# A change to a kernel

A Trainium2 kernel in raw Bass. Each change is traced through the code before it is run; then its result is given, and at the end why.

## The inputs

From the reference program:

~~~python
kernel_name = 'mk_hybrid_d1_jaxref_r4_cbfbf7'
_drawn_inputs = setup_inputs
def setup_inputs(seed: int=0):
    np.random.seed(seed)
    _w = jnp.asarray
    def _L0_attn_a_setup():
        import jax, jax.numpy as jnp
        import numpy as np
        D_MODEL = 256
        N_HEAD = 16
        SEQ = 512
        BATCH = 2
        key = jax.random.key(seed)
        x = jax.random.normal(key, (BATCH, SEQ, D_MODEL), dtype=jnp.float32)
        return {'x': x}
    _L0_attn_a_in = _L0_attn_a_setup()
    def _L0_attn_b_setup():
        import jax, jax.numpy as jnp
        import numpy as np
        B, S, D = (4, 512, 256)
        GAMMA = 1.0
        key = jax.random.key(seed)
        ks = jax.random.split(key, 9)
        scale = 1.0 / np.sqrt(D)
        return {'x': jax.random.normal(ks[0], (B, S, D), dtype=jnp.float32), 'Wq': jax.random.normal(ks[1], (D, D), dtype=jnp.float32) * scale, 'bq': jax.random.normal(ks[2], (D,), dtype=jnp.float32) * 0.01, 'Wk': jax.random.normal(ks[3], (D, D), dtype=jnp.float32) * scale, 'bk': jax.random.normal(ks[4], (D,), dtype=jnp.float32) * 0.01, 'Wv': jax.random.normal(ks[5], (D, D), dtype=jnp.float32) * scale, 'bv': jax.random.normal(ks[6], (D,), dtype=jnp.float32) * 0.01, 'Wo': jax.random.normal(ks[7], (D, D), dtype=jnp.float32) * scale, 'bo': jax.random.normal(ks[8], (D,), dtype=jnp.float32) * 0.01}
    _L0_attn_b_in = _L0_attn_b_setup()
    def _L0_ffn_setup():
        import jax, jax.numpy as jnp
        import numpy as np
        B, T, D, F_FF, E, K = (8, 512, 256, 1024, 8, 2)
        key = jax.random.key(seed)
        ks = jax.random.split(key, 6)
        s = 1.0 / np.sqrt(D)
        return {'x': jax.random.normal(ks[0], (B, T, D), jnp.float32), 'Wr': jax.random.normal(ks[1], (D, E), jnp.float32) * s, 'W1': jax.random.normal(ks[2], (E, D, F_FF), jnp.float32) * s, 'b1': jax.random.normal(ks[3], (E, F_FF), jnp.float32) * 0.01, 'W2': jax.random.normal(ks[4], (E, F_FF, D), jnp.float32) * (1.0 / np.sqrt(F_FF)), 'b2': jax.random.normal(ks[5], (E, D), jnp.float32) * 0.01}
    _L0_ffn_in = _L0_ffn_setup()
    _d = {'L0_attn_a_x': _L0_attn_a_in['x'], 'L0_attn_b_Wq': _L0_attn_b_in['Wq'], 'L0_attn_b_bq': _L0_attn_b_in['bq'], 'L0_attn_b_Wk': _L0_attn_b_in['Wk'], 'L0_attn_b_bk': _L0_attn_b_in['bk'], 'L0_attn_b_Wv': _L0_attn_b_in['Wv'], 'L0_attn_b_bv': _L0_attn_b_in['bv'], 'L0_attn_b_Wo': _L0_attn_b_in['Wo'], 'L0_attn_b_bo': _L0_attn_b_in['bo'], 'L0_ffn_Wr': _L0_ffn_in['Wr'], 'L0_ffn_W1': _L0_ffn_in['W1'], 'L0_ffn_b1': _L0_ffn_in['b1'], 'L0_ffn_W2': _L0_ffn_in['W2'], 'L0_ffn_b2': _L0_ffn_in['b2']}
    _x0 = _d['L0_attn_a_x']
    _d['L0_attn_a_x'] = jax.random.normal(jax.random.fold_in(jax.random.key(seed), 1), (2, 2048, 256), dtype=_x0.dtype)
    del _x0
    return _d
def setup_inputs(seed=0):
    import zlib
    import numpy as np
    out = dict(_drawn_inputs(seed))
    spreads = {}
    factors = {'L0_attn_b_bv': 7.633, 'L0_attn_b_bo': 8.0, 'L0_ffn_b1': 8.0, 'L0_ffn_b2': 6.736}
    for name, (base, spread) in spreads.items():
        noise = np.random.default_rng([zlib.crc32(name.encode()), seed]).standard_normal(out[name].shape)
        drawn = base * np.exp(spread * noise) if base else spread * noise
        out[name] = jnp.asarray(drawn.astype(out[name].dtype))
    for name, factor in factors.items():
        out[name] = (out[name] * factor).astype(out[name].dtype)
    return out
~~~

## The kernel

This version passes the check below. Parts that the changes do not touch are left out, as marked.

~~~python
from contextlib import ExitStack
import numpy as np
import concourse.bass as bass
from concourse import mybir
F32 = mybir.dt.float32
F32R = mybir.dt.float32r
F16 = mybir.dt.float16
U32 = mybir.dt.uint32
I32 = mybir.dt.int32
ALU = mybir.AluOpType
ACT = mybir.ActivationFunctionType
AX = mybir.AxisListType
P = 128
EPS = 1e-5
NB, S, D = 2, 2048, 256
TILES = S // P
CHUNK = 512
CHUNKS = S // CHUNK
# ... lines 19 to 23 left out
E, F = 8, 1024
FT = F // P
TOPK = 2
class Program:
    def __init__(self, nc, ctx, args):
# ... lines 29 to 38 left out
        self.stats = sb("stats", [P, TILES, 6], F32)
# ... lines 40 to 45 left out
    def sb(self, ctx):
        return lambda name, shape, dt: ctx.enter_context(self.nc.sbuf_tensor(name, shape, dt))
    def ps(self, ctx):
        return lambda name, shape, dt: ctx.enter_context(self.nc.psum_tensor(name, shape, dt))
# ... lines 50 to 57 left out
class Norm:
    CHAIN = 11
    def __init__(self, pr, st, b):
        self.pr, self.b = pr, b
        self.s_stats, self.s_aggr, self.s_chain = pr.sems(st, f"stats{b}", f"aggr{b}", f"newton{b}")
    def stats(self, dve, t):
        dve.bn_stats(self.pr.stats[:, t, :], self.pr.x[:, self.b * TILES + t, :]).then_inc(self.s_stats, 1)
    def rest(self, dve):
        pr, b = self.pr, self.b
        for t in range(TILES):
            dve.wait_ge(self.s_stats, t + 1)
            dve.bn_aggr(pr.mv[:, b, t, :], pr.stats[:, t, :]).then_inc(self.s_aggr, 1)
        dve.wait_ge(self.s_aggr, TILES)
        v, y, a, c = pr.vare[:], pr.rstd[:, b, :], pr.newton[:, 0, :], pr.newton[:, 1, :]
        dve.tensor_scalar(v, pr.mv[:, b, :, 1], EPS, None, ALU.add).then_inc(self.s_chain, 1)
        dve.wait_ge(self.s_chain, 1)
        dve.tensor_scalar(y.bitcast(I32), v.bitcast(I32), -0.5, float(0x5F3759DF), ALU.mult, ALU.add)\
           .then_inc(self.s_chain, 1)
        for i in range(3):
            dve.wait_ge(self.s_chain, 3 * i + 2)
            dve.scalar_tensor_tensor(out=a, in0=v, scalar=-0.5, in1=y, op0=ALU.mult, op1=ALU.mult).then_inc(self.s_chain, 1)
            dve.wait_ge(self.s_chain, 3 * i + 3)
            dve.tensor_tensor(c, a, y, ALU.mult).then_inc(self.s_chain, 1)
            dve.wait_ge(self.s_chain, 3 * i + 4)
            dve.scalar_tensor_tensor(out=y, in0=c, scalar=1.5, in1=y, op0=ALU.add, op1=ALU.mult).then_inc(self.s_chain, 1)
        dve.wait_ge(self.s_chain, self.CHAIN)
    def whole(self, dve):
        for t in range(TILES):
            self.stats(dve, t)
        self.rest(dve)
def setup(pr):
    nc = pr.nc
    s_x, s_w, s_zero, s_made, s_turned = pr.sems("setup", "x", "w", "zero", "made", "turned")
# ... lines 91 to 125 left out
def head_attention(pr, b):
    nc, x = pr.nc, pr.x
    st = f"a{b}"
    with ExitStack() as ctx:
# ... lines 130 to 143 left out
        turned = scores[:].bitcast(F16)
        heads_out = ps(f"{st}_out", [P, 2, CHUNK], F32)
        norm = Norm(pr, st, b) if b == 0 else None
# ... lines 147 to 151 left out
        steps, group_end = [], []
        for c in range(CHUNKS):
            for g in range(GROUPS):
                for kt in range(TPC * (c + 1)):
                    steps.append((c, g, kt))
                group_end.append(len(steps))
        masked = []
        for n, (c, g, kt) in enumerate(steps):
            if kt >= TPC * c:
                masked += [2 * n, 2 * n + 1]
        masks_by = [sum(1 for u in masked if u <= i) for i in range(2 * len(steps))]
# ... lines 163 to 165 left out
        with nc.Block() as block:
            @block.vector
            def _(dve):
                dve.memset(fixed[:].bitcast(F32), 0.0).then_inc(s_zero, 1)
                if norm is not None:
                    norm.whole(dve)
                for t in range(TILES + 2):
# ... lines 173 to 181 left out
                    if t >= 2:
# ... lines 183 to 187 left out
                        src = turned[:, 3 + u % 3, :].rearrange("p (r n) -> p r n", r=PAIRS)
                        dve.tensor_copy(view[0:64, :, 0, :], src[0:64]).then_inc(s_efix, 1)
                        dve.tensor_copy(view[64:128, :, 1, :], src[64:128]).then_inc(s_efix, 1)
                for i, (c, g) in enumerate((c, g) for c in range(CHUNKS) for g in range(GROUPS)):
# ... lines 192 to 204 left out
                    if i == 4:
                        next_norm.whole(dve)
            @block.scalar
            def _(act):
                for t in range(TILES + 2):
# ... lines 210 to 217 left out
                    if t >= 2:
                        u = t - 2
                        act.wait_ge(s_tmov, u + 1)
                        act.activation(moving[:, :, u * P:(u + 1) * P],
                                       turned[:, u % 3, :].rearrange("p (r n) -> p r n", r=PAIRS), ACT.Copy).then_inc(s_emov, 1)
                for n, (c, g, kt) in enumerate(steps):
# ... lines 224 to 245 left out
            def _(pe):
                for t in range(TILES):
# ... lines 248 to 253 left out
                    for split, bank, turned_tile in ((split_m, t % 3, s_tmov), (split_f, 3 + t % 3, s_tfix)):
                        for r in range(PAIRS):
                            mm = pe.transpose(turned[:, bank, r * P:(r + 1) * P],
# ... lines 257 to 264 left out
                def products(n):
                    c, g, kt = steps[n]
# ... lines 267 to 282 left out
                for n, (c, g, kt) in enumerate(steps):
# ... lines 284 to 288 left out
                            pe.wait_ge(s_exp, u - SR + 1)
                        for h in range(2):
                            head = 4 * g + 2 * a + h
                            mm = pe.matmul(scores[:, 2 * (u % SR) + h, 0:w], fixed[:, head, kt * P:(kt + 1) * P],
                                           moving[:, head // 2, q0:q0 + w], start=True, stop=True)
                        mm.then_inc(s_scores, 1)
                    if n >= 1:
                        products(n - 1)
                    if turned_groups < len(group_end) and n == group_end[turned_groups] + 2:
                        turn_out(turned_groups)
                        turned_groups += 1
                products(len(steps) - 1)
                for i in range(turned_groups, len(group_end)):
                    turn_out(i)
class NormedColumns:
    RING = 4
    def __init__(self, pr, st, sb, banks):
        self.pr, self.banks = pr, banks
        self.xn = sb(f"{st}_xn", [P, self.RING, D], F32)
        self.hi = sb(f"{st}_xhi", [P, KD, S], F32R)
        self.lo = sb(f"{st}_xlo", [P, KD, S], F32R)
        self.s_xn, self.s_turn, self.s_hi, self.s_lo = pr.sems(st, "xn", "turn", "xhi", "xlo")
    def bank(self, use):
        return self.banks[use % len(self.banks)].rearrange("p (k n) -> p k n", k=KD)
    def norm(self, dve, use, b, pair):
        if use >= self.RING // 2:
            dve.wait_ge(self.s_turn, use - self.RING // 2 + 1)
        for i in range(2):
            t = 2 * pair + i
            dve.tensor_scalar(self.xn[:, (2 * use + i) % self.RING, :], self.pr.x[:, b * TILES + t, :],
                              self.pr.mv[:, b, t, 0:1], self.pr.rstd[:, b, t:t + 1], ALU.subtract, ALU.mult)\
               .then_inc(self.s_xn, 1)
    def turn(self, pe, use):
        n = len(self.banks)
        if use >= n:
            pe.wait_ge(self.s_lo, use - n + 1)
        pe.wait_ge(self.s_xn, 2 * use + 2)
        for i in range(2):
            for k in range(KD):
                mm = pe.transpose(self.bank(use)[:, k, i * P:(i + 1) * P],
                                  self.xn[:, (2 * use + i) % self.RING, k * P:(k + 1) * P], self.pr.ident[:])
        mm.then_inc(self.s_turn, 1)
    def high(self, act, use, pair):
        act.wait_ge(self.s_turn, use + 1)
        act.activation(self.hi[:, :, 2 * P * pair:2 * P * (pair + 1)], self.bank(use), ACT.Copy).then_inc(self.s_hi, 1)
    def low(self, dve, use, pair):
        dve.wait_ge(self.s_hi, use + 1)
        cols = slice(2 * P * pair, 2 * P * (pair + 1))
        dve.tensor_tensor(self.lo[:, :, cols], self.bank(use), self.hi[:, :, cols].bitcast(F32), ALU.subtract)\
           .then_inc(self.s_lo, 1)
def split_product(pe, out, fixed_hi, fixed_lo, moving_hi, moving_lo, first, last):
    pe.matmul(out, fixed_hi, moving_hi, start=first, stop=False)
    pe.matmul(out, fixed_hi, moving_lo, start=False, stop=False)
    return pe.matmul(out, fixed_lo, moving_hi, start=False, stop=last)
def add_columns(pr, st, turn_bank, b=0):
    s_turned, s_added = pr.sems(st, "result_turned", "result_added")
    def tensor(pe, c, half, result, s_result):
        n = c * (TPC // 2) + half
        pe.wait_ge(s_result, KD * (c + 1))
        if n >= 1:
            pe.wait_ge(s_added, n)
        for t in range(2):
            for k in range(KD):
                q = (2 * half + t) * P
                mm = pe.transpose(turn_bank[:, (t * KD + k) * P:(t * KD + k + 1) * P], result[:, k, q:q + P], pr.ident[:])
        mm.then_inc(s_turned, 1)
    def vector(dve, c, half):
        n = c * (TPC // 2) + half
        dve.wait_ge(s_turned, n + 1)
        xv = pr.x[:, b * TILES + c * TPC + 2 * half:b * TILES + c * TPC + 2 * half + 2, :]
        dve.tensor_tensor(xv, xv, turn_bank[:].rearrange("p (t d) -> p t d", t=2), ALU.add).then_inc(s_added, 1)
    return tensor, vector, s_turned, s_added
def mixture(pr, layer):
    nc = pr.nc
    st = f"f{layer}"
    with ExitStack() as ctx:
        sb, ps = pr.sb(ctx), pr.ps(ctx)
        raw1 = sb(f"{st}_raw1", [P, TOPK, KD, F], F32)
        raw2 = sb(f"{st}_raw2", [P, TOPK, FT, D], F32)
        w1h = sb(f"{st}_w1h", [P, TOPK, KD, F], F32R)
# ... lines 369 to 375 stand in the diff
        ysb = sb(f"{st}_y", [P, KD, CHUNK], F32)
        xp = sb(f"{st}_xp", [P, 4, D], F32)
        BR = TOPK * (FT + KD)
        brow = sb(f"{st}_brow", [BR, P], F32)
        bcol = sb(f"{st}_bcol", [P, NB, BR], F32)
        b2w = sb(f"{st}_b2w", [P, NB, 2, KD], F32)
        pooled = sb(f"{st}_pooled", [P, KD], F32)
        logits = sb(f"{st}_logits", [1, E], F32)
        best = sb(f"{st}_best", [1, 8], F32)
        best_i = sb(f"{st}_best_i", [1, NB, 8], U32)
        gate = sb(f"{st}_gate", [1, 8], F32)
        gates = sb(f"{st}_gates", [P, NB, TOPK], F32)
        hps = ps(f"{st}_h", [P, 2, CHUNK], F32)
        yps = ps(f"{st}_ypsum", [P, 2 * KD, CHUNK], F32)
        misc = ps(f"{st}_misc", [P, CHUNK], F32)
        side = ps(f"{st}_side", [P, CHUNK], F32)
        cols = NormedColumns(pr, st, sb, [side[:]])
        norms = {b: Norm(pr, st, b) for b in range(NB)}
        (s_xp, s_sum, s_pooled, s_logit, s_logits, s_best, s_besti, s_diff, s_tanh, s_gate, s_spread, s_gates,
         s_b2w, s_bturn, s_bcol) = pr.sems(
            st, "xp", "sum", "pooled", "logit", "logits", "best", "besti", "diff", "tanh", "gate", "spread", "gates",
            "b2w", "bturn", "bcol")
        s_braw, s_wh, s_wl, s_h, s_gelu, s_hh, s_hl, s_used, s_y = pr.sems(
            st, "braw", "wh", "wl", "h", "gelu", "hh", "hl", "used", "y")
        s_raw = pr.sems(st, "raw1_0", "raw2_0", "raw1_1", "raw2_1")
        add_tensor, add_vector, s_rturned, s_added = add_columns(pr, st, misc)
        CS = TOPK * FT
        BS = CHUNKS * CS
        steps = [(q, c, e, j) for q in range(NB) for c in range(CHUNKS) for e in range(TOPK) for j in range(FT)]
        WP = 16
        def part(i):
            e, w, k = i // 8, (i % 8) // 4, i % 4
            if w == 0:
                views = [m[:, e, :, 256 * k:256 * k + 256] for m in (raw1, w1h, w1l)]
# ... lines 410 to 415 stand in the diff
            c, a = divmod(at, CS)
            last_batch = q == NB - 1
            if not (last_batch and c == CHUNKS - 1):
                first = {7: 0, 10: 1}
                pair = lambda i: (q, 2 * (c + 1) + i) if c < CHUNKS - 1 else (q + 1, i)
                for f, i in first.items():
# ... lines 422 to 450 stand in the diff
            def _(sp):
                for q in range(NB):
                    sp.wait_ge(s_besti, q + 1)
                    for e in range(TOPK):
                        n = sp.value_load(best_i[0:1, q, e:e + 1], min_val=0, max_val=E - 1)
                        if q >= 1:
                            sp.wait_ge(s_wl, WP * (q - 1) + 8 * e + 4)
                        sp.dma_start(raw1[:, e], pr.W1[bass.ds(n, 1)].rearrange("o (k p) f -> p (o k) f", p=P)).then_inc(s_raw[2 * e], 16)
                        if q >= 1:
                            sp.wait_ge(s_bturn, q)
                        sp.dma_start(brow[FT * e:FT * e + FT, :], pr.b1[bass.ds(n, 1)].rearrange("o (j p) -> (o j) p", p=P)).then_inc(s_braw, 16)
                        o = TOPK * FT + KD * e
                        sp.dma_start(brow[o:o + KD, :], pr.b2[bass.ds(n, 1)].rearrange("o (k p) -> (o k) p", p=P)).then_inc(s_braw, 16)
                        if q >= 1:
                            sp.wait_ge(s_wl, WP * (q - 1) + 8 * e + 8)
                        sp.dma_start(raw2[:, e], pr.W2[bass.ds(n, 1)].rearrange("o (j p) d -> p (o j) d", p=P)).then_inc(s_raw[2 * e + 1], 16)
            @block.tensor
            def _(pe):
                use = [0]
                def do(kind, what):
                    if kind == "turn":
                        if use[0] == 0:
                            pe.wait_ge(s_logits, 1)
                        cols.turn(pe, use[0])
                        use[0] += 1
                    elif kind == "sum":
                        q, t = what
                        pe.wait_ge(s_xp, TILES * q + t + 1)
                        if t == 0 and q >= 1:
                            pe.wait_ge(cols.s_lo, use[0])
                        for k in range(KD):
# ... lines 482 to 498 stand in the diff
                def up(n):
                    q, c, e, j = steps[n]
                    if c == 0:
                        pe.wait_ge(s_wl, WP * q + 8 * e + j // 2 + 1)
                    if e == 0 and j == 0:
                        pe.wait_ge(cols.s_lo, (TILES // 2) * q + 2 * (c + 1))
                    if n >= 2:
                        pe.wait_ge(s_gelu, n - 1)
                    for k in range(KD):
                        mm = split_product(pe, hps[:, n % 2, :], w1h[:, e, k, j * P:(j + 1) * P], w1l[:, e, k, j * P:(j + 1) * P],
                                           cols.hi[:, k, c * CHUNK:(c + 1) * CHUNK], cols.lo[:, k, c * CHUNK:(c + 1) * CHUNK],
                                           k == 0, k == KD - 1)
                    mm.then_inc(s_h, 1)
                def down(n):
                    q, c, e, j = steps[n]
                    chunk = CHUNKS * q + c
                    if c == 0:
                        pe.wait_ge(s_wl, WP * q + 8 * e + 4 + j // 2 + 1)
                    if e == 0 and j == 0 and chunk >= 2:
                        pe.wait_ge(s_y, KD * (chunk - 1))
                    pe.wait_ge(s_hl, n + 1)
                    for k in range(KD):
                        mm = split_product(pe, yps[:, KD * (chunk % 2) + k, :], w2h[:, e, j, k * P:(k + 1) * P],
                                           w2l[:, e, j, k * P:(k + 1) * P], hh[:, n % HR, :], hl[:, n % HR, :],
                                           e == 0 and j == 0, e == TOPK - 1 and j == FT - 1)
# ... lines 524 to 534 stand in the diff
                    if n < len(steps):
                        for work in beside(n):
                            do(*work)
                for half in range(2):
                    add_tensor(pe, NB * CHUNKS - 1, half, ysb, s_y)
            @block.scalar
            def _(act):
                use = [0]
                def do(kind, what):
                    if kind == "turn":
                        cols.high(act, use[0], what[1])
                        use[0] += 1
                    elif kind == "route":
                        act.wait_ge(s_diff, what + 1)
                        act.activation(gate[0:1, 2:3], gate[0:1, 0:1], ACT.Tanh, scale=0.5).then_inc(s_tanh, 1)
                        act.activation(gate[0:1, 3:4], gate[0:1, 0:1], ACT.Tanh, scale=-0.5).then_inc(s_tanh, 1)
                    elif kind == "weights":
                        q, i = what
                        arrived, (raw, hi, lo) = part(i)
                        act.wait_ge(arrived, 16 * (q + 1))
                        if q >= 1:
                            last = (q - 1) * BS + (CHUNKS - 1) * CS + FT * (i // 8 + 1)
                            act.wait_ge(s_h if i % 8 < 4 else s_used, last)
                        act.activation(hi, raw, ACT.Copy).then_inc(s_wh, 1)
                for work in before:
                    do(*work)
                for n, (q, c, e, j) in enumerate(steps):
                    if c == 0 and e == 0 and j == 0:
                        act.wait_ge(s_bcol, q + 1)
                    act.wait_ge(s_h, n + 1)
                    if n >= HR:
                        act.wait_ge(s_hl, n - HR + 1)
                    act.activation(gel[:, n % HR, :], hps[:, n % 2, :], ACT.Gelu, bias=bcol[:, q, FT * e + j:FT * e + j + 1])\
                       .then_inc(s_gelu, 1)
                    for work in beside(n):
                        do(*work)
            @block.vector
            def _(dve):
                normed, lows = [0], [0]
                def do(kind, what):
                    if kind == "norm":
                        q, pair = what
                        cols.norm(dve, normed[0], q, pair)
# ... lines 578 to 600 stand in the diff
                        dve.max(best[:], logits[:]).then_inc(s_best, 1)
# ... lines 602 to 611 stand in the diff
                        q = what
                        dve.wait_ge(s_bturn, q + 1)
                        dve.tensor_copy(bcol[:, q, :], side[:, 0:BR]).then_inc(s_bcol, 1)
                        dve.wait_ge(s_bcol, q + 1)
                        dve.wait_ge(s_gates, q + 1)
                        o = TOPK * FT
                        dve.tensor_scalar(b2w[:, q, 0, :], bcol[:, q, o:o + KD], gates[:, q, 0:1], None, ALU.mult).then_inc(s_b2w, 1)
                        dve.wait_ge(s_b2w, 2 * q + 1)
                        dve.scalar_tensor_tensor(out=b2w[:, q, 1, :], in0=bcol[:, q, o + KD:o + 2 * KD], scalar=gates[:, q, 1:2],
                                                 in1=b2w[:, q, 0, :], op0=ALU.mult, op1=ALU.add).then_inc(s_b2w, 1)
                    elif kind == "weights":
                        q, i = what
                        arrived, (raw, hi, lo) = part(i)
                        dve.wait_ge(s_wh, WP * q + i + 1)
                        dve.tensor_tensor(lo, raw, hi.bitcast(F32), ALU.subtract).then_inc(s_wl, 1)
                def result(chunk):
                    q = chunk // CHUNKS
                    dve.wait_ge(s_used, (chunk + 1) * CS)
                    dve.wait_ge(s_b2w, 2 * (q + 1))
                    if chunk >= 1:
                        dve.wait_ge(s_rturned, (TPC // 2) * chunk)
                    for k in range(KD):
                        dve.tensor_scalar(ysb[:, k, :], yps[:, KD * (chunk % 2) + k, :], b2w[:, q, 1, k:k + 1], None, ALU.add)\
                           .then_inc(s_y, 1)
                for work in before:
                    do(*work)
                for n, (q, c, e, j) in enumerate(steps):
                    dve.wait_ge(s_gelu, n + 1)
                    if n >= HR:
                        dve.wait_ge(s_used, n - HR + 1)
                    dve.tensor_scalar(hh[:, n % HR, :], gel[:, n % HR, :], gates[:, q, e:e + 1], None, ALU.mult).then_inc(s_hh, 1)
                    dve.wait_ge(s_hh, n + 1)
# ... lines 644 to 653 stand in the diff
                for half in range(2):
                    add_vector(dve, NB * CHUNKS - 1, half)
class DistanceWeights:
    def __init__(self, pr, ctx):
        nc = pr.nc
        sb = pr.sb(ctx)
        self.hi, self.lo = {}, {}
        for name in ("q", "k", "vo"):
            self.hi[name] = sb(f"w{name}_hi", [P, KD, D], F32R)
            self.lo[name] = sb(f"w{name}_lo", [P, KD, D], F32R)
        s_w, s_vturn, s_vcol, s_vo, s_bvo, s_vo32, s_hi, s_lo, s_bias = pr.sems(
            "dw", "w", "vturn", "vcol", "vo", "bvo", "vo32", "hi", "lo", "bias")
        with ExitStack() as tmp:
            tsb, ps = pr.sb(tmp), pr.ps(tmp)
            raw = {n: tsb(f"w{n}_raw", [P, KD, D], F32) for n in ("q", "k", "v", "o", "vo")}
            vcol = tsb("wv_turned", [P, KD, D], F32)
            turn = ps("dw_turn", [P, KD, D], F32)
            prod = ps("dw_prod", [P, KD, D], F32)
            bias = ps("dw_bias", [P, KD], F32)
            block = tmp.enter_context(nc.Block())
            @block.sync
            def _(sp):
                for n, w in (("v", pr.Wv), ("o", pr.Wo), ("q", pr.Wq), ("k", pr.Wk)):
                    sp.dma_start(raw[n][:], w.rearrange("(k p) n -> p k n", p=P)).then_inc(s_w, 16)
            @block.tensor
            def _(pe):
                pe.wait_ge(s_w, 64)
                for r in range(KD):
                    for k in range(KD):
                        mm = pe.transpose(turn[:, k, r * P:(r + 1) * P], raw["v"][:, r, k * P:(k + 1) * P], pr.ident[:])
                mm.then_inc(s_vturn, 1)
                pe.wait_ge(s_vcol, 1)
                for r in range(KD):
                    for k in range(KD):
                        mm = pe.matmul(prod[:, r, :], vcol[:, k, r * P:(r + 1) * P], raw["o"][:, k, :],
                                       start=(k == 0), stop=(k == KD - 1))
                mm.then_inc(s_vo, 1)
                for m in range(KD):
                    for k in range(KD):
                        mm = pe.matmul(bias[:, m:m + 1], raw["o"][:, k, m * P:(m + 1) * P], pr.bias_b[:, 2, k:k + 1],
                                       start=(k == 0), stop=(k == KD - 1))
                mm.then_inc(s_bvo, 1)
            @block.vector
            def _(dve):
                dve.wait_ge(s_vturn, 1)
                dve.tensor_copy(vcol[:], turn[:]).then_inc(s_vcol, 1)
                dve.wait_ge(s_vo, 1)
                dve.tensor_copy(raw["vo"][:], prod[:]).then_inc(s_vo32, 1)
                dve.wait_ge(s_vo32, 1)
                dve.wait_ge(s_w, 64)
                for n in ("q", "k", "vo"):
                    dve.tensor_copy(self.hi[n][:], raw[n][:]).then_inc(s_hi, 1)
                for i, n in enumerate(("q", "k", "vo")):
                    dve.wait_ge(s_hi, i + 1)
                    dve.tensor_tensor(self.lo[n][:], raw[n][:], self.hi[n][:].bitcast(F32), ALU.subtract).then_inc(s_lo, 1)
                dve.wait_ge(s_bvo, 1)
                dve.tensor_tensor(pr.bvo[:], bias[:], pr.bias_b[:, 3, :], ALU.add).then_inc(s_bias, 1)
def distance_weights(pr, ctx):
    return DistanceWeights(pr, ctx)
def distance_attention(pr, b, w):
    nc = pr.nc
    st = f"b{b}"
    with ExitStack() as ctx:
        sb, ps = pr.sb(ctx), pr.ps(ctx)
        hi = {n: sb(f"{st}_{n}hi", [P, KD, S], F32R) for n in "qk"}
        lo = {n: sb(f"{st}_{n}lo", [P, KD, S], F32R) for n in "qk"}
        vhi = sb(f"{st}_vhi", [P, TILES, D], F32R)
        vlo = sb(f"{st}_vlo", [P, TILES, D], F32R)
        qsq = sb(f"{st}_qsq", [P, S], F32)
        nksq = sb(f"{st}_nksq", [P, TILES], F32)
        banks = ps(f"{st}_banks", [P, 3, CHUNK], F32)
        outs = ps(f"{st}_outs", [P, 2 * KD, CHUNK], F32)
        misc = ps(f"{st}_misc", [P, CHUNK], F32)
        with ExitStack() as part:
            psb = pr.sb(part)
            cols = NormedColumns(pr, st, psb, [banks[:, i, :] for i in range(3)])
            qk32 = psb(f"{st}_qk32", [P, 2, KD, CHUNK], F32)
            square = psb(f"{st}_square", [P, 2, KD, CHUNK], F32)
            s_v, s_vhi, s_vlo, s_p, s_p32, s_phi, s_plo, s_sq, s_len, s_lenc = pr.sems(
                st, "v", "vhi", "vlo", "p", "p32", "phi", "plo", "sq", "len", "lenc")
            tasks = [(n, c) for n in "kq" for c in range(CHUNKS)]
            with nc.Block() as block:
                @block.tensor
                def _(pe):
                    for u in range(TILES // 2):
                        cols.turn(pe, u)
# ... lines 740 to 804 left out
                def _(dve):
                    for u in range(TILES // 2 + 1):
                        if u < TILES // 2:
                            cols.norm(dve, u, b, u)
                        if u >= 1:
                            cols.low(dve, u - 1, u - 1)
# ... lines 811 to 833 left out
        with ExitStack() as part:
# ... lines 835 to 846 left out
            add_tensor, add_vector, s_rturned, s_added = add_columns(pr, st, misc, b)
            next_norm = Norm(pr, st, 1 - b)
            steps = [(c, kt) for c in range(CHUNKS) for kt in range(TILES)]
            def summed(n):
                return (TILES - 1) * (n // TILES) + max(n % TILES, 1)
            with nc.Block() as block:
                @block.tensor
                def _(pe):
                    def scores(n):
                        c, kt = steps[n]
# ... lines 857 to 863 left out
                    def values(n):
                        c, kt = steps[n]
# ... lines 866 to 879 left out
                    LAG = 3
                    for n in range(len(steps) + LAG):
                        if n < len(steps):
                            scores(n)
                        if n >= LAG:
                            values(n - LAG)
                        c, at = divmod(n, TILES)
                        if 1 <= c < CHUNKS and at == 3:
                            denominator(c - 1)
                        if 1 <= c < CHUNKS and at in (7, 9):
                            add_tensor(pe, c - 1, (at - 7) // 2, ysb, s_y)
# ... lines 891 to 894 left out
                def _(act):
# ... lines 896 to 901 left out
                    for n, (c, kt) in enumerate(steps):
# ... lines 903 to 909 left out
                    second(len(steps) - 1)
                @block.gpsimd
                def _(pool):
                    done = 0
                    for n, (c, kt) in enumerate(steps):
# ... lines 915 to 927 left out
                def _(dve):
# ... lines 929 to 948 left out
                    for n in range(len(steps) + 1):
                        if n < len(steps):
                            c, kt = steps[n]
# ... lines 952 to 959 left out
                        c, at = divmod(n, TILES)
                        if 8 <= n < 8 + TILES:
                            next_norm.stats(dve, n - 8)
                        if n == 8 + TILES:
                            next_norm.rest(dve)
                        if 1 <= c < CHUNKS and at == 4:
                            result(c - 1)
                        if 1 <= c < CHUNKS and at in (7, 9):
                            add_vector(dve, c - 1, (at - 7) // 2)
                    result(CHUNKS - 1)
                    for half in range(2):
                        add_vector(dve, CHUNKS - 1, half)
# ... lines 972 to 998 left out
def kernel(**inputs):
# ... lines 1000 to 1003 left out
    for name in _INS:
        a = np.ascontiguousarray(inputs[name])
        arrays[f"in_{name}"] = a
        args.append(nc.dram_tensor(f"in_{name}", a.shape, mybir.dt.from_np(a.dtype), kind="ExternalInput").ap())
    args.append(nc.dram_tensor("out_0", (NB, S, D), F32, kind="ExternalOutput").ap())
# ... lines 1009 to 1011 left out
~~~

## The check

Each version is built for the chip and then run in the instruction-level simulator with its race detector on. The run must end, and the outputs must be finite and agree with the reference within bounds. A version can fail by a data race, a semaphore race, a deadlock, NaN or inf, wrong values, a read of memory that it has not written, or a refusal by the build. The simulator fills memory that was never written with NaN and refuses most reads of bytes that still belong to an earlier tile.

## Change 1, to the kernel above

~~~diff
--- before.py
+++ after.py
@@ -369,7 +369,7 @@
         w1l = sb(f"{st}_w1l", [P, TOPK, KD, F], F32R)
         w2h = sb(f"{st}_w2h", [P, TOPK, FT, D], F32R)
         w2l = sb(f"{st}_w2l", [P, TOPK, FT, D], F32R)
-        HR = 3
+        HR, LAG = 4, 3
         gel = sb(f"{st}_gelu", [P, HR, CHUNK], F32)
         hh = sb(f"{st}_hh", [P, HR, CHUNK], F32R)
         hl = sb(f"{st}_hl", [P, HR, CHUNK], F32R)
@@ -410,6 +410,7 @@
             else:
                 views = [m[:, e, 2 * k:2 * k + 2, :] for m in (raw2, w2h, w2l)]
             return s_raw[2 * e + w], views
+        sums = (29, 30, 31, 32, 33, 34)
         def beside(n):
             q, at = divmod(n, BS)
             work = []
@@ -422,29 +423,33 @@
                     if f <= a <= f + 2:
                         work.append((("norm", "turn", "low")[a - f], pair(i)))
             if not last_batch:
-                if 29 <= at <= 36:
-                    work += [("sum", (q + 1, 2 * (at - 29))), ("sum", (q + 1, 2 * (at - 29) + 1))]
-                if at == 37:
-                    work.append(("route", q + 1))
-                if at == 44:
-                    work.append(("gates", q + 1))
-                if at == 47:
-                    work.append(("biases", q + 1))
+                if at < 16:
+                    work.append(("stats", (1, at)))
+                if at == 16:
+                    work.append(("norms", 1))
+                if at in sums:
+                    work += [("xp", (q + 1, t)) for t in range(3 * sums.index(at), min(3 * sums.index(at) + 3, TILES))]
+                if at - 1 in sums:
+                    work += [("sum", (q + 1, t)) for t in range(3 * sums.index(at - 1), min(3 * sums.index(at - 1) + 3, TILES))]
+                work += [(kind, q + 1) for kind, when in
+                         (("pool", 37), ("logits", 38), ("route", 39), ("gate", 41), ("spread", 42), ("gates", 43),
+                          ("turn_biases", 45), ("biases", 46)) if at == when]
                 if 56 <= at:
                     work.append(("weights", (q + 1, at - 56)))
-                if at == 20:
-                    work.append(("norms", 1))
             else:
-                if at == 20:
+                if at < 16:
+                    work.append(("stats", (0, at)))
+                if at == 16:
                     work.append(("norms", 0))
             if at < 8:
                 work.append(("weights", (q, 8 + at)))
             return work
         before = []
         for t in range(TILES):
-            before.append(("sum", (0, t)))
-        before += [("route", 0), ("norm", (0, 0)), ("norm", (0, 1)), ("turn", (0, 0)), ("low", (0, 0)),
-                   ("turn", (0, 1)), ("low", (0, 1)), ("gates", 0), ("biases", 0)]
+            before += [("xp", (0, t)), ("sum", (0, t))]
+        before += [("pool", 0), ("logits", 0), ("route", 0), ("norm", (0, 0)), ("norm", (0, 1)), ("turn", (0, 0)),
+                   ("low", (0, 0)), ("turn", (0, 1)), ("low", (0, 1)), ("gate", 0), ("spread", 0), ("gates", 0),
+                   ("turn_biases", 0), ("biases", 0)]
         before += [("weights", (0, i)) for i in range(8)]
         with nc.Block() as block:
             @block.sync
@@ -482,17 +487,17 @@
                             mm = pe.matmul(side[:, k:k + 1], xp[:, t % 4, k * P:(k + 1) * P], pr.ones[:, 0:1],
                                            start=(t == 0 and k == 0), stop=(t == TILES - 1), skip_group_check=True)
                         mm.then_inc(s_sum, 1)
-                    elif kind == "route":
+                    elif kind == "logits":
                         pe.wait_ge(s_pooled, what + 1)
                         for k in range(KD):
                             mm = pe.matmul(side[0:1, 0:E], pooled[:, k:k + 1], pr.wr[:, k, :], start=(k == 0), stop=(k == KD - 1))
                         mm.then_inc(s_logit, 1)
-                    elif kind == "gates":
+                    elif kind == "spread":
                         pe.wait_ge(s_gate, what + 1)
                         pe.wait_ge(cols.s_lo, use[0])
                         pe.wait_ge(s_logits, what + 1)
                         pe.matmul(side[:, 0:TOPK], pr.ones[0:1, :], gate[0:1, 4:4 + TOPK], start=True, stop=True).then_inc(s_spread, 1)
-                    elif kind == "biases":
+                    elif kind == "turn_biases":
                         pe.wait_ge(s_braw, 4 * 16 * (what + 1))
                         pe.wait_ge(s_gates, what + 1)
                         pe.transpose(side[:, 0:BR], brow[:], pr.ident[0:BR, 0:BR]).then_inc(s_bturn, 1)
@@ -524,11 +529,11 @@
                     mm.then_inc(s_used, 1)
                 for work in before:
                     do(*work)
-                for n in range(len(steps) + 2):
+                for n in range(len(steps) + LAG):
                     if n < len(steps):
                         up(n)
-                    if n >= 2:
-                        down(n - 2)
+                    if n >= LAG:
+                        down(n - LAG)
                     chunk, at = divmod(n, CS)
                     if 1 <= chunk < NB * CHUNKS and at in (4, 6):
                         add_tensor(pe, chunk - 1, (at - 4) // 2, ysb, s_y)
@@ -578,23 +583,25 @@
                         normed[0] += 1
                     elif kind == "low":
                         q, pair = what
-                        if q >= 1:
-                            pass
                         cols.low(dve, lows[0], pair)
                         lows[0] += 1
+                    elif kind == "stats":
+                        norms[what[0]].stats(dve, what[1])
                     elif kind == "norms":
-                        norms[what].whole(dve)
-                    elif kind == "sum":
+                        norms[what].rest(dve)
+                    elif kind == "xp":
                         q, t = what
                         n = TILES * q + t
                         if n >= 4:
                             dve.wait_ge(s_sum, n - 3)
                         dve.tensor_scalar(xp[:, t % 4, :], pr.x[:, q * TILES + t, :], pr.mv[:, q, t, 0:1],
                                           pr.rstd[:, q, t:t + 1], ALU.subtract, ALU.mult).then_inc(s_xp, 1)
-                    elif kind == "route":
+                    elif kind == "pool":
                         q = what
                         dve.wait_ge(s_sum, TILES * (q + 1))
                         dve.tensor_scalar(pooled[:], side[:, 0:KD], 1.0 / S, None, ALU.mult).then_inc(s_pooled, 1)
+                    elif kind == "route":
+                        q = what
                         dve.wait_ge(s_logit, q + 1)
                         dve.tensor_copy(logits[:], side[0:1, 0:E]).then_inc(s_logits, 1)
                         dve.wait_ge(s_logits, q + 1)
@@ -602,10 +609,12 @@
                         dve.wait_ge(s_best, q + 1)
                         dve.max_index(best_i[:, q, :], best[:], logits[:]).then_inc(s_besti, 1)
                         dve.tensor_tensor(gate[0:1, 0:1], best[0:1, 0:1], best[0:1, 1:2], ALU.subtract).then_inc(s_diff, 1)
-                    elif kind == "gates":
+                    elif kind == "gate":
                         q = what
                         dve.wait_ge(s_tanh, 2 * (q + 1))
                         dve.tensor_scalar(gate[0:1, 4:6], gate[0:1, 2:4], 0.5, 0.5, ALU.mult, ALU.add).then_inc(s_gate, 1)
+                    elif kind == "gates":
+                        q = what
                         dve.wait_ge(s_spread, q + 1)
                         dve.tensor_copy(gates[:, q, :], side[:, 0:TOPK]).then_inc(s_gates, 1)
                     elif kind == "biases":
@@ -644,10 +653,10 @@
                     dve.scalar_tensor_tensor(out=hl[:, n % HR, :], in0=gel[:, n % HR, :], scalar=gates[:, q, e:e + 1],
                                              in1=hh[:, n % HR, :].bitcast(F32), op0=ALU.mult, op1=ALU.subtract).then_inc(s_hl, 1)
                     chunk, at = divmod(n, CS)
-                    if chunk >= 1 and at == 2:
+                    if chunk >= 1 and at == 3:
                         result(chunk - 1)
-                    if chunk >= 1 and at in (4, 6):
-                        add_vector(dve, chunk - 1, (at - 4) // 2)
+                    if chunk >= 1 and at in (5, 6):
+                        add_vector(dve, chunk - 1, at - 5)
                     for work in beside(n):
                         do(*work)
                 result(NB * CHUNKS - 1)
~~~

### Trace

1. The diff, in order.
- Ring: `HR` goes 3 to 4 and `LAG = 3` is new. `gel`, `hh`, `hl` grow by one 512-column slot each, 6 KiB per partition in all.
- `beside`: the routing work for batch 1 is split into `xp`, `sum`, `pool`, `logits`, `route`, `gate`, `spread`, `gates`, `turn_biases`, `biases` at new steps. Norm statistics go to at 0..15, `rest` to 16.
- `before`: the same kinds, spelled out.
- Tensor engine: `route`, `gates`, `biases` are renamed `logits`, `spread`, `turn_biases`. All write bank `side`.
- Tensor loop: `down` lags by 3.
- Vector: new kinds over `side`, `gate`, `pr.stats`. `result` moves to at 3, `add_vector` to at 5 and 6.

2. Ring: can slot n % 4 be overwritten early? Vector step n waits `s_used >= n - 3`, so down(n-4) has finished; the tensor engine issues it in iteration n-1. For n = 4 that is down(0) in iteration 3, before up(4). The scalar engine waits `s_hl >= n - 3` before rewriting `gel`. At n = 127, down(123) is issued in iteration 126. The tail issues down(125..127) in iterations 128..130. The two `hps` banks remain guarded by `s_gelu >= n - 1`. No cycle, no overwrite.

3. Results: vector step 16c+3 waits `s_used >= 16c`, which is met by down(16c-1) in tensor iteration 16c+2. add_tensor at 16c+4 waits `s_y >= 2c`, supplied at vector step 16c+3. Half 0 is turned in iteration 16c+4 and added at vector step 16c+5. Half 1 waits `s_added`, is turned in iteration 16c+6 and added at vector step 16c+6. None needs a later step of its partner, so this runs without deadlock.

4. Statistics: do they read settled x? For q = 0 they read batch 1, which is first changed after step 64. For q = 1, stats(0, 12) comes at step 76, while tiles 12 and 13 are added at step 69 and tiles 14 and 15 at step 70. The later step 71 issues `hh`, and `dve.wait_ge(s_hh, n + 1)` waits on it. The Trainium skill states that the vector queue is strict FIFO and that an intervening vector op removes the stale read. Several ops stand between. `rest` at 16 counts its 16 `s_stats` increments, and mv and rstd of batch 1 are first read at step 29. Closed.

5. Sum placement: `sums` covers tiles 0..15 in threes, with the last trip taking only tile 15. `xp` has a ring of 4: n >= 4 waits `s_sum >= n - 3`. At step 30 the vector engine writes xp tiles 3..5. Tiles 4 and 5 have n = 20, 21 and wait for sums 17 and 18, meaning tiles 0 and 1, which tensor iteration 30 issues in its trio 0..2. That iteration needs only xp from step 29. No cycle.

6. Bank `side` for q = 0, in step order. `cols` has the single bank `side[:]`, and `first = {7: 0, 10: 1}` gives, in chunk 2 (at = 32 + a): norm 39, turn 40, low 41; norm 42, turn 43, low 44. The new kinds add pool 37, logits 38, route 39, gate 41, spread 42, gates 43, turn_biases 45. Is each reader finished before the next tensor write?

7. Pool to logits: the tensor engine waits `s_pooled >= 2` before writing logits. Closed.

8. Logits to turn 40. The reader is `dve.tensor_copy(logits[:], side[0:1, 0:E])` in vector step 39. In `beside(39)` the norm work is appended before `("route", 1)`, so the vector engine normalises first and copies afterwards. The turn in tensor iteration 40 waits `s_lo >= use` (the low of step 28) and `s_xn >= 2 * use + 2` (the norm of step 39). `s_logits` is waited for only `if use[0] == 0`. Up(40) waits `s_gelu >= 39` and down(37) waits `s_hl >= 38`; neither covers the copy. So the transposes into `side[:, 0:512]` may start once that norm is done, with the copy behind it still reading partition 0, columns 0..7. Before the change route was at 37, so its copy preceded the norm of 39 on the vector queue and `s_xn` covered it.

9. Spread to turn 43. Tensor iteration 42 writes `side[:, 0:TOPK]` and increments `s_spread`. Its reader is `dve.tensor_copy(gates[:, q, :], side[:, 0:TOPK])` in vector step 43. The turn of at 43 (a = 11) waits for the low of 41 and the norm of 42, both earlier on the vector queue than the copy. Up(43) asks `s_gelu >= 42` and down(40) asks `s_hl >= 41`. Nothing waits for `s_gates >= 2` before the transposes; that wait first stands in turn_biases at 45. Moreover, vector step 43 cannot begin before gelu 43, which needs up(43), while the tensor engine goes directly on through down(40) to the turn. The overwrite is thus likely to happen in time as well. Previously spread and gates were both at 44, after turn 43, with the spread held by `s_lo` and later writes by `s_gates`.

10. Remaining places: turn_biases at 45 waits `s_gates`, and low 44 precedes biases 46 on the vector queue. Does turn_biases wait for low 44? Tensor iteration 45 waits `s_gates >= 2`, which covers only vector step 43; low 44 reads all of `side`. Down(42) waits `s_hl >= 43`, and up(45) waits `s_gelu >= 44`, so `side[:, 0:20]` may be overwritten beneath low 44 too. In `before`, turns and lows precede gate, and the spread waits `s_lo`; the first turn waits `s_logits`. Those are ordered.

11. Weighing: the ring, lag and statistics hold. Bank `side` has three tensor writes with no order against vector reads, the first at step 40 against the logits copy, the plainest at step 43 against the gates copy. The missing order is present on every schedule, and the Trainium skill also warns that two engines in one PSUM bank and quadrant collide. With the race detector on, a data race on `side` is the expected first failure, ahead of any wrong gate values.

Verdict before the run: it fails with a data race (chance of passing: 4 in 100).

### Result

The version failed with a data race.

~~~text
PsumBankConflict: PSUM bank conflict (core 0): PE WRITE(f0_side) and the earlier DVE READ(f0_side) both use PSUM bank 7, partitions 0-31, and nothing orders them: the earlier instruction is DVE instruction #599 and engine PE is only synchronized with DVE instructions through #598.
Prior Instruction I-11458 : DVE TensorCopy wait:S[f0_logit]>=2 out=[dt.float32@f0_logits_set:[[8, 1], [1, 8]]] in=[dt.float32@f0_side_set:[[512, 1], [1, 8]]]  update:S[f0_logits]++1
Current Instruction I-9106 :  PE Matmult wait:S[f0_xn]>=14 out=[dt.float32@f0_side_set:[[512, 128], [1, 128]]] in=[dt.float32@ident_set:[[128, 128], [1, 128]], dt.float32@f0_xn_set:[[1024, 128], [1, 128]]] start_tensor_calc=True stop_tensor_calc=True is_transpose=True tile_size=(128, 128) tile_position=(0, 0) 
  Fi
~~~

## Trying a fix

Step 8 found it: DVE #599 is the `f0_logits` copy from `f0_side`, while PE's transpose, waiting `f0_xn` >= 14, is synchronized only through #598. Steps 9 and 10 name two likewise unordered writes, mended too. The message is cut after "Fi".

~~~diff
--- before.py
+++ after.py
@@ -433,5 +433,5 @@
                     work += [("sum", (q + 1, t)) for t in range(3 * sums.index(at - 1), min(3 * sums.index(at - 1) + 3, TILES))]
                 work += [(kind, q + 1) for kind, when in
-                         (("pool", 37), ("logits", 38), ("route", 39), ("gate", 41), ("spread", 42), ("gates", 43),
+                         (("pool", 37), ("logits", 38), ("route", 38), ("gate", 40), ("spread", 41), ("gates", 41),
                           ("turn_biases", 45), ("biases", 46)) if at == when]
                 if 56 <= at:
@@ -499,4 +499,5 @@
                         pe.matmul(side[:, 0:TOPK], pr.ones[0:1, :], gate[0:1, 4:4 + TOPK], start=True, stop=True).then_inc(s_spread, 1)
                     elif kind == "turn_biases":
+                        pe.wait_ge(cols.s_lo, use[0])
                         pe.wait_ge(s_braw, 4 * 16 * (what + 1))
                         pe.wait_ge(s_gates, what + 1)
~~~

The logits copy at 38 now precedes norm 39, and the gates copy at 41 precedes norm 42, so `s_xn` covers both before turns 40 and 43. The new `s_lo` wait holds turn_biases behind low 44. The risk is a cycle in a shared step, but spread 41 needs low 41, which precedes gates on the vector queue, and up(41) is already issued. A race elsewhere that the first one hid remains possible. Chance of passing: 88 in 100.

The patched version passed the check.

The run confirms that both edits together pass; the patched version was not run on a chip. It cures the fault: the copies now precede norms 39 and 42 on the vector queue, and turn_biases waits for low 44. Neither edit was tested alone. It gives up the one-step gaps between logits and route and between spread and gates. The turns at 40 and 43 still have no `s_logits` or `s_gates` wait of their own for the copies of batch 1 and rely on this placement.

## Why change 1 failed

The rule, from the message and the Trainium skill's PSUM page, is that two engines must be ordered per bank and quadrant. A wait for a semaphore raised by an earlier vector op does not cover a read queued behind it. Before the change, route at 37 put its copy ahead of norm 39. Spread at 44 waited `s_lo` for low 44. The page reports error 1004 and wrong reads on a collision, so a chip run is exposed to harm (not run).

The trace in hindsight. The forecast was right, and step 8 decided it. Recounting gives use 6 at step 40, `s_lo >= 6` from low 28, `s_gelu >= 39` and `s_hl >= 38`, all as written.

Steps 9 and 10 named two further faults, turn 43 against the gates copy and turn_biases 45 against low 44. The message does not reach them, but the code confirms both. The patched version keeps the ring, lag, result, statistics and sum lines of steps 2 to 5, and its pass agrees with those steps. Steps 3, 8 and 10 use KD = 2, and the chunk and tile counts of steps 3 and 4 use TPC = 4; both definitions are in left-out lines, but the printed shapes fix the values.

To carry over. When work items sharing one PSUM bank are moved to other steps of an interleaved schedule, list every read of the bank in the reader's queue order. Check that the next tensor write is ordered, directly or through another engine's waits, after a semaphore raised by that read, by a later compute op of its engine or by a drain behind it, and not just after an operation queued before it. The same holds for any two engines that access one bank and quadrant.
